# A change to a kernel

A Trainium2 kernel in raw Bass. Each change is traced through the code before it is run; then its result is given, and at the end why.

## The inputs

From the reference program:

~~~python
kernel_name = 'mk_xattn_seq_d2_seqx_r4_e37ab4'
~~~

The reference program's inputs, by name, type and shape:

~~~text
x: float32 [32, 128, 512]
ctx_2048: float32 [32, 128, 512]
mask_Bx1xSxS2_ff0: float32 [32, 1, 128, 128]
L0_xattn_w_qk: float32 [128, 128]
L0_xattn_w_v: float32 [128, 128]
L0_xattn_b_v: float32 [128]
L0_xattn_w_t: float32 [128, 128]
L0_xattn_b_t: float32 [128]
L1_xattn_Wq: float32 [512, 512]
L1_xattn_bq: float32 [512]
L1_xattn_Wk: float32 [512, 128]
L1_xattn_bk: float32 [128]
L1_xattn_Wv: float32 [512, 128]
L1_xattn_bv: float32 [128]
L1_xattn_Wo: float32 [512, 512]
L1_xattn_bo: float32 [512]
L1_xattn_gamma: float32 [512]
L1_xattn_beta: float32 [512]
~~~

## The kernel

This version passes the check below. Parts that the changes do not touch are left out, as marked.

~~~python
from contextlib import ExitStack
import numpy as np
import concourse.bass as bass
from concourse import mybir
F32 = mybir.dt.float32
F32R = mybir.dt.float32r
I32 = mybir.dt.int32
ALU = mybir.AluOpType
ACT = mybir.ActivationFunctionType
AX = mybir.AxisListType
P = 128
B = 32
PAIRS = B // 2
N = 512
KC = N // P
KV = 8
G = 4
# ... lines 18 to 25 left out
BW = P + 2
MROWS = 2 * G * 2
C_ID = 0
# ... lines 29 to 56 stand in the diff
    now = [n for n, s in uses if s in stages]
    before = [n for n, s in uses if s in stages_before]
    assert len(now) % slots == 0 and len(before) % slots == 0
    plan = {}
# ... lines 61 to 68 left out
def build_xattn(nc, x, ctx, mask, w_qk, w_v, w_t, b_t, Wq, Wk, Wv, Wo, bo, gamma, beta, columns, consts, out):
    es = ExitStack()
    with es:
        def sb(name, shape, dt=F32):
            return es.enter_context(nc.sbuf_tensor(name, shape, dt))
        def ps(name, shape):
            return es.enter_context(nc.psum_tensor(name, shape, F32))
        cst = sb("cst", [P, C_ALL])
        ident = cst[:, C_ID:C_ID + P]
        kvmask = cst[:, C_KVMASK:C_KVMASK + KV]
        ones_eo = cst[:, C_ONES:C_ONES + 4 * HD].rearrange("p (o c) -> p o c", o=2)
# ... lines 80 to 89 stand in the diff
        gram_h = sb("gram_h", [P, P], F32R)
        gram_l = sb("gram_l", [P, P], F32R)
        cw_h = sb("cw_h", [P, CW], F32R)
# ... lines 93 to 95 left out
        setup = att[:].rearrange("p a b n -> p (a b n)")
        cw_s = setup[:, 4 * N:4 * N + CW]
        wqk_s, wv_s, wt_s, wtT_s = (setup[:, 5 * N + n * P:5 * N + (n + 1) * P] for n in range(4))
# ... lines 99 to 136 left out
        qstack = sb("qstack", [P, KV // 2, 2, G, P], F32R)
        kstack = sb("kstack", [P, 2, KV, P], F32R)
        vts = sb("vts", [P, 2, P])
        v2 = sb("v2", [P, 2, KV, 2 * HD])
        qh = sb("qh", [P, 2, G, P], F32R)
        ql = sb("ql", [P, 2, G, P], F32R)
        maxima = sb("maxima", [P, 2, G * KV])
        mrow = sb("mrow", [P, 2, KV // 2, 2, 2 * G], F32R)
        mrep = sb("mrep", [2 * G * KV, G, P], F32R)
        prob = sb("prob", [P, KV, G * P])
# ... lines 147 to 161 left out
        SEMS = dict(
            xh_done=2, x_split=2, yh_done=2, y_split=2, kb_done=2, kp_done=1, ta_done=4, tv_done=2, xrb_done=2, gam_done=2, out_ready=2, ln_var=6, ln_step=13,
            z_ps=2, tva_ps=8, et_ps=2, k_ps=1, v_ps=1, vt_ps=2, en_ps=8, b_ps=4,
            q_ps=4, r_ps=2, mx_ps=16, m_ps=2, st_ps=16, den_ps=2, o_ps=2, wo_ps=2,
# ... lines 166 to 168 left out
            x2_done=2, x2l_done=2, etl_done=2, kl_done=1, ql_done=4, max_done=16, mrow_done=4, mrep_done=2, dinv_done=2,
            at_done=2, atl_done=2, res_done=2, bns_done=2, ln_sums=1, ln_guess=1,
        )
        sem = {k: es.enter_context(nc.semaphore(k)) for k in SEMS}
        x_in = es.enter_context(nc.semaphore("x_in"))
# ... lines 174 to 179 stand in the diff
        wqk_in = es.enter_context(nc.semaphore("wqk_in"))
        w0_in = es.enter_context(nc.semaphore("layer0_weights_in"))
        wkv_in = es.enter_context(nc.semaphore("wkv_in"))
        wq_in = es.enter_context(nc.semaphore("wq_in"))
        wo_in = es.enter_context(nc.semaphore("wo_in"))
        rows_in = es.enter_context(nc.semaphore("rows_in"))
        allmask_in = es.enter_context(nc.semaphore("allmask_in"))
        setup_pe = es.enter_context(nc.semaphore("setup_pe"))
        setup_dve = es.enter_context(nc.semaphore("setup_dve"))
        cw_ready = es.enter_context(nc.semaphore("cw_ready"))
        wkv_high = es.enter_context(nc.semaphore("wkv_high"))
        wkv_ready = es.enter_context(nc.semaphore("wkv_ready"))
        wq_high = es.enter_context(nc.semaphore("wq_high"))
        wq_ready = es.enter_context(nc.semaphore("wq_ready"))
        wo_high = es.enter_context(nc.semaphore("wo_high"))
        wo_ready = es.enter_context(nc.semaphore("wo_ready"))
        mask_sums_done = es.enter_context(nc.semaphore("mask_sums_done"))
        flag_marks = es.enter_context(nc.semaphore("flag_marks"))
        flag_ps = es.enter_context(nc.semaphore("flag_ps"))
        last_rows = es.enter_context(nc.semaphore("last_rows"))
        flag_ready = es.enter_context(nc.semaphore("flag_ready"))
        zeros_ready = es.enter_context(nc.semaphore("zeros_ready"))
        def wait(eng, name, pair, n):
            value = pair * SEMS[name] + (n + 1)
            if isinstance(value, int) and value <= 0:
                return
            eng.wait_ge(sem[name], value)
        RELEASE = {}
        for j in range(2):
# ... lines 209 to 212 left out
            RELEASE[f"m{j}"] = ("mrep_done", j, 2)
# ... lines 214 to 241 left out
        block = es.enter_context(nc.Block())
        @block.sync
        def _(sp):
            def load_x(pair):
                sp.dma_start(xs[:], x[bass.ts(pair, 2)].rearrange("b c n -> c b n")).then_inc(x_in, 16)
            def load_y(pair):
                sp.dma_start(ys[:], ctx[bass.ts(pair, 2)].rearrange("b c n -> c b n")).then_inc(y_in, 16)
            def load_mask(pair):
                sp.dma_start(mk[:], mask[bass.ts(pair, 2)].rearrange("b o l s -> l (b o) s")).then_inc(mask_in, 16)
            def store(pair, j):
                sp.dma_start(out[bass.ds(pair * 2 + j, 1)].rearrange("b l h -> l b h"),
                             outb[:, j:j + 1, :]).then_inc(out_sem[j], 16)
            def stack_q(q):
                wait(sp, "ql_done", q, G - 1)
                wait(sp, "st_ps", q - 1, 15)
                for p in range(KV // 2):
# ... lines 258 to 268 stand in the diff
                wait(sp, "st_ps", i - 1, 15)
                for p in range(KV // 2):
                    rows, heads = slice(32 * p, 32 * p + 32), slice(2 * p, 2 * p + 2)
                    for part, src in enumerate((kbh[rows, :, heads], kbh[rows, :, heads], kpl[rows])):
                        sp.dma_start(kstack[32 * part:32 * part + 32, :, heads].bitcast(F32),
                                     src.bitcast(F32)).then_inc(kstack_in, 16)
            def iteration(i, load_next, s1, s2, s3, setup=False):
                if load_next:
                    wait(sp, "x_split", i, 1)
                    load_x(i + 1)
                if setup:
                    sp.dma_start(stage_w, Wq.rearrange("(k p) n -> p k n", p=P)).then_inc(wq_in, 16)
                    for dst, src in ((bo_b, bo), (gamma_b, gamma), (beta_b, beta)):
                        sp.dma_start(dst[:], src.partition_broadcast(P)).then_inc(rows_in, 16)
                    sp.wait_ge(mask_sums_done, 1)
# ... lines 284 to 290 stand in the diff
                            sp.wait_ge(last_rows, 3)
                        else:
                            wait(sp, "out_ready", i - 2, j)
                        store(i - 2, j)
                if s1:
                    if not isinstance(i, int) or i > 0:
# ... lines 297 to 306 stand in the diff
            load_x(0)
            sp.dma_start(cst[:], consts).then_inc(cst_in, 16)
            for dst, src in ((wt_s, w_t), (wv_s, w_v), (cols[:], columns),
                             (cb_s[:, A0:A0 + P], b_t.partition_broadcast(P))):
                sp.dma_start(dst, src).then_inc(w0_in, 16)
            load_y(0)
            sp.dma_start(stage_kv[:, 0], Wk.rearrange("(k p) n -> p k n", p=P)).then_inc(wkv_in, 16)
            sp.dma_start(stage_kv[:, 1], Wv.rearrange("(k p) n -> p k n", p=P)).then_inc(wkv_in, 16)
            sp.dma_start(all_masks, mask.rearrange("b o l s -> (b o l s)").rearrange("(p f) -> p f", p=P)
                         ).then_inc(allmask_in, 16)
            iteration(0, True, True, False, False, setup=True)
            iteration(1, True, True, True, False)
            iteration(2, True, True, True, True)
            with sp.Fori(3, PAIRS - 1) as i:
# ... lines 321 to 324 left out
            for j in range(2):
                sp.wait_ge(out_sem[j], 16 * PAIRS)
        @block.gpsimd
        def _(pool):
            one_col = ones_eo[:, 0, 0:1].broadcast_to([P, N])
# ... lines 330 to 338 left out
            def split_y(i, j):
# ... lines 340 to 342 left out
                nc.gpsimd.tensor_tensor(yh[:, j], ys[:, j], one_col, ALU.mult).then_inc(sem["yh_done"], 1)
                wait(pool, "yh_done", i, j)
                nc.gpsimd.tensor_tensor(yl[:, j], ys[:, j], yh[:, j].bitcast(F32), ALU.subtract
# ... lines 346 to 352 stand in the diff
                                            kvmask.unsqueeze(2).broadcast_to(shape), ALU.mult
                                            ).then_inc(sem["kb_done"], 1)
                shape = [P, 2, 2, P]
                nc.gpsimd.tensor_tensor(kpl[:], kl[:].bitcast(F32).unsqueeze(2).broadcast_to(shape),
                                        parity.unsqueeze(1).unsqueeze(3).broadcast_to(shape), ALU.mult
                                        ).then_inc(sem["kp_done"], 1)
            def add_bias(i, j, h):
                wait(pool, "ta_raw", i, 4 * j + 2 * h + 1)
                part = ta[:, j, 2 * h:2 * h + 2]
                nc.gpsimd.tensor_tensor(part, part, cb_s[:].unsqueeze(1).broadcast_to([P, 2, CW]), ALU.add
                                        ).then_inc(sem["ta_done"], 1)
            def scale_values(i, j):
# ... lines 365 to 367 left out
                nc.gpsimd.tensor_tensor(part, part, rowinv[:, j].unsqueeze(2).broadcast_to([P, KC, BW]), ALU.mult
# ... lines 369 to 456 left out
        def _(pe):
            mm = nc.tensor.matmul
# ... lines 459 to 465 left out
            mm(outt[:, 0:P], b0_s.broadcast_to([P, P]), wtT_s, start=True, stop=True).then_inc(setup_pe, 1)
            pe.wait_ge(setup_dve, 3)
            def z_project(i, plan, j):
# ... lines 469 to 473 left out
                mm(o, gram_l[:], xh[:, j], start=False, stop=True).then_inc(sem["z_ps"], 1)
            def tva_project(i, plan, j, k):
# ... lines 476 to 481 left out
                mm(o[:, 0:X0], a, cw_l[:, 0:X0], start=False, stop=True).then_inc(sem["tva_ps"], 1)
            def energy(i, plan, j, n):
                name = f"en{j}{n}"
                if n == 0:
                    wait(pe, "zl_done", i, j)
                    wait(pe, "y_split", i, j)
                wait_slot(pe, plan, name, i)
                o = wide[:, slot(plan, name)]
                a, b = yh[:, j, bass.ts(n, P)], yl[:, j, bass.ts(n, P)]
                mm(o, a, zh[:, j], start=True, stop=False)
                mm(o, a, zl[:, j], start=False, stop=False)
                mm(o, b, zh[:, j], start=False, stop=True).then_inc(sem["en_ps"], 1)
            def attend(i, plan, j, h):
                name = f"b{j}{h}"
                if h == 0:
                    wait(pe, "tv_done", i, j)
                wait_slot(pe, plan, name, i)
                for half in range(2):
                    m = 2 * h + half
                    o = wide[:, slot(plan, name), half * 256:half * 256 + BW]
                    for n in range(KC):
                        last = mm(o, att[:, j, n, bass.ts(m, P)], ta[:, j, n, 0:BW], start=n == 0, stop=n == KC - 1)
                last.then_inc(sem["b_ps"], 1)
            def ctx_transpose(i, plan, j):
                name = f"et{j}"
                if j == 0:
                    pe.wait_ge(y_in, i * 16 + 16)
                wait_slot(pe, plan, name, i)
                for k in range(KC):
                    last = nc.tensor.transpose(gen[:, slot(plan, name), bass.ts(k, P)], ys[:, j, bass.ts(k, P)], ident)
                last.then_inc(sem["et_ps"], 1)
            def kv_project(i, plan, name, n, done):
                wait(pe, "etl_done", i, 1)
                wait_slot(pe, plan, name, i)
                o = gen[:, slot(plan, name), 0:2 * P]
                for k in range(KC):
                    mm(o, wkv_h[:, n, k], eth[:, k], start=k == 0, stop=False)
                    mm(o, wkv_h[:, n, k], etl[:, k], start=False, stop=False)
                    last = mm(o, wkv_l[:, n, k], eth[:, k], start=False, stop=k == KC - 1)
                last.then_inc(sem[done], 1)
# ... lines 522 to 526 left out
            def q_project(q, plan, i, g):
# ... lines 528 to 532 left out
                for k in range(KC):
                    mm(o, wq_h[:, k, g], x2h[:, k], start=k == 0, stop=False)
                    mm(o, wq_h[:, k, g], x2l[:, k], start=False, stop=False)
                    last = mm(o, wq_l[:, k, g], x2h[:, k], start=False, stop=k == KC - 1)
                last.then_inc(sem["q_ps"], 1)
            def residual_transpose(q, plan, i, j):
                name = f"r{j}"
                wait(pe, "x2_done", q, j)
                wait_slot(pe, plan, name, i)
                for k in range(KC):
                    last = nc.tensor.transpose(gen[:, slot(plan, name), bass.ts(k, P)], x2[:, k, j], ident)
                last.then_inc(sem["r_ps"], 1)
            def max_scores(q, plan, i, j, g, half, masked):
                name = f"mx{j}{g}{half}"
                if half == 0:
                    wait(pe, "ql_done", q, g)
                if g == 0 and half == 0:
                    wait(pe, "kb_done", q, j)
                wait_slot(pe, plan, name, i)
                o = wide[:, slot(plan, name)]
                last = mm(o, qh[:, j, g], kbh[:, j, 4 * half:4 * half + 4], start=True, stop=not masked)
                if masked:
                    last = mm(o, ident, mk[:, j].unsqueeze(1).broadcast_to([P, 4, P]), start=False, stop=True)
                last.then_inc(sem["mx_ps"], 1)
            def max_spread(q, plan, i, j):
                name = f"m{j}"
                wait(pe, "mrow_done", q, 2 * j + 1)
                wait_slot(pe, plan, name, i)
# ... lines 561 to 579 stand in the diff
            def weigh(q, j, dst, operand, done):
                wait(pe, "prob_done", q, 8 * j + 7)
                wait(pe, "at_done", q, j - 1)
                for odd in range(2):
                    for p in range(KV // 2):
                        last = mm(dst[32 * p:32 * p + 32, :], operand(2 * p + odd, odd), prob[:, 2 * p + odd],
                                  start=odd == 0, stop=odd == 1, tile_position=(0, 32 * p))
                last.then_inc(sem[done], 1)
            def denominators(q, j):
                weigh(q, j, den, lambda kv, odd: ones_eo[:, odd], "den_ps")
            def values(q, j):
                if j == 0:
                    wait(pe, "v2_done", q, 3)
                weigh(q, j, outt, lambda kv, odd: v2[:, j, kv], "o_ps")
            def out_project(q, plan, i, j):
                name = f"wo{j}"
                if isinstance(i, int) and i == 1 and j == 0:
# ... lines 597 to 600 left out
                for g in range(G):
                    mm(o, ath[:, g], wo_h[:, g], start=g == 0, stop=False)
                    mm(o, ath[:, g], wo_l[:, g], start=False, stop=False)
                    last = mm(o, atl[:, g], wo_h[:, g], start=False, stop=g == G - 1)
                last.then_inc(sem["wo_ps"], 1)
            def iteration(i, plan, s0, s1, s2, masked):
                q = i - 1
                def both_max_scores(j, g):
                    max_scores(q, plan, i, j, g, 0, masked)
                    max_scores(q, plan, i, j, g, 1, masked)
# ... lines 611 to 613 left out
                for n in range(3):
                    if s2:
                        q_project(q, plan, i, n)
                    if s1:
                        energy(i, plan, 0, n)
                    if s2 and n > 0:
                        both_max_scores(0, n - 1)
                if s2:
                    q_project(q, plan, i, 3)
                for g in range(2, G):
                    if s1:
                        tva_project(i, plan, 1, 2 * g - 4)
                        tva_project(i, plan, 1, 2 * g - 3)
                    if s2:
                        both_max_scores(0, g)
# ... lines 629 to 685 stand in the diff
            pe.wait_ge(cw_ready, 1)
            iteration(0, FIRST, True, True, False, False)
            pe.wait_ge(flag_marks, 1)
            mm(den[0:1, 0:1], flag_col[:, 0:1], ones_eo[:, 0, 0:1], start=True, stop=False)
            mm(den[0:1, 0:1], flag_col[:, 1:2], ones_eo[:, 0, 0:1], start=False, stop=True).then_inc(flag_ps, 1)
# ... lines 691 to 693 left out
            def rest(masked):
                if masked:
                    pe.wait_ge(mask_in, 16)
                iteration(1, SECOND, True, True, True, masked)
                with pe.Fori(2, PAIRS - 1) as i:
                    if masked:
                        pe.wait_ge(mask_in, i * 16)
                    iteration(i, FULL, True, True, True, masked)
                if masked:
                    pe.wait_ge(mask_in, (PAIRS - 1) * 16)
                iteration(PAIRS - 1, NEXT_TO_LAST, False, True, True, masked)
                if masked:
                    pe.wait_ge(mask_in, PAIRS * 16)
                iteration(PAIRS, LAST, False, False, True, masked)
# ... lines 708 to 712 left out
        def _(act):
# ... lines 714 to 718 left out
            def exp_energy(i, plan, j, n):
                wait(act, "negmax_done", i, 4 * j + n)
                wait(act, "b_ps", i - 1, 2 * j + 1)
                nc.scalar.activation(att[:, j, n], wide[:, slot(plan, f"en{j}{n}")], exp_f,
                                     bias=negmax[:, j, n:n + 1], accum_out=rowsum[:, j, n:n + 1]
                                     ).then_inc(sem["exp_done"], 1)
# ... lines 725 to 730 left out
            def ctx_high(i, plan, j):
                wait(act, "et_ps", i, j)
                wait(act, "q_ps", i - 1, 3)
                nc.scalar.activation(eth[:, :, j], gen[:, slot(plan, f"et{j}")].rearrange("p (k s) -> p k s", k=KC),
                                     copy_f).then_inc(sem["eth_done"], 1)
            def k_high(i, plan):
                wait(act, "k_ps", i, 0)
                wait(act, "kb_done", i - 1, 1)
                nc.scalar.activation(kh[:], gen[:, slot(plan, "k"), 0:2 * P].rearrange("p (j s) -> p j s", j=2),
                                     ident_f, bias=bk_s).then_inc(sem["kh_done"], 1)
            def v_biased(i, plan):
                wait(act, "v_ps", i, 0)
                wait(act, "vt_ps", i - 1, 1)
                nc.scalar.activation(vts[:], gen[:, slot(plan, "v"), 0:2 * P].rearrange("p (j s) -> p j s", j=2),
                                     ident_f, bias=bv_s).then_inc(sem["vts_done"], 1)
# ... lines 746 to 753 left out
            def x2_high(i, j):
                wait(act, "x2_done", i, j)
                wait(act, "v_ps", i, 0)
                nc.scalar.activation(x2h[:, :, j], x2[:, :, j], copy_f).then_inc(sem["x2h_done"], 1)
            def q_high(q, plan, g):
                wait(act, "q_ps", q, g)
                wait(act, "st_ps", q - 1, 15)
                nc.scalar.activation(qh[:, :, g], gen[:, slot(plan, f"q{g}"), 0:2 * P].rearrange("p (j l) -> p j l", j=2),
                                     ident_f, bias=bq_s[:, g:g + 1]).then_inc(sem["qh_done"], 1)
            def residual(q, plan, j):
                wait(act, "r_ps", q, j)
                wait(act, "nrm_done", q - 1, j)
                nc.scalar.activation(res[:, j], gen[:, slot(plan, f"r{j}")], copy_f).then_inc(sem["xr_done"], 1)
            def exp_scores(q, plan, j, kv):
                wait(act, "st_ps", q, 8 * j + kv)
                if kv == 0:
                    wait(act, "o_ps", q, j - 1)
                    if isinstance(q, int) and q == 0 and j == 0:
                        act.wait_ge(wo_ready, 1)
                nc.scalar.activation(prob[:, kv], wide[:, slot(plan, f"st{j}{kv}")], exp_f
                                     ).then_inc(sem["prob_done"], 1)
            def at_high(q, j):
                wait(act, "at_done", q, j)
                wait(act, "wo_ps", q, j - 1)
                nc.scalar.activation(ath[:], at[:].rearrange("p (g l) -> p g l", g=G), copy_f
                                     ).then_inc(sem["ath_done"], 1)
            def normalise(q, j):
                wait(act, "ln_step", q, 12)
                store_before = q * 16
                if not isinstance(store_before, int) or store_before > 0:
# ... lines 784 to 786 left out
            def sum_masks(half):
                act.wait_ge(allmask_in, 16)
                part = all_masks[:, half * B * P // 2:(half + 1) * B * P // 2]
                nc.scalar.activation(part, part, ACT.Abs, accum_out=mask_sums[:, half:half + 1]
                                     ).then_inc(mask_sums_done, 1)
            def iteration(i, plan, s0, s1, s2, s3, setup=False):
                q = i - 1
                if s2:
                    x2_high(q, 1)
# ... lines 796 to 798 left out
                for n in range(3):
                    if s2:
                        q_high(q, plan, n)
                    if s1:
                        exp_energy(i, plan, 0, n)
# ... lines 804 to 808 left out
                if s3:
                    normalise(i - 2, 0)
                    if s1 or s2:
# ... lines 812 to 853 stand in the diff
                if s1:
                    v_place(i, plan, 0)
                    v_place(i, plan, 1)
                if setup:
# ... lines 858 to 860 left out
                    sum_masks(1)
                    act.wait_ge(wo_in, 16)
# ... lines 863 to 870 stand in the diff
            iteration(0, FIRST, True, True, False, False, setup=True)
            iteration(1, SECOND, True, True, True, False)
# ... lines 873 to 879 left out
        def _(dve):
            tt, stt, cp = nc.vector.tensor_tensor, nc.vector.scalar_tensor_tensor, nc.vector.tensor_copy
# ... lines 882 to 886 left out
            cp(gram_h[:], gen[:, 0, 0:P]).then_inc(setup_dve, 1)
            cp(wtT_s, den[:, 0:P]).then_inc(setup_dve, 1)
# ... lines 889 to 891 left out
            cp(cw_s[:, X0:CW], ident)
            cp(cw_s[:, A0:X0], den[:, 0:P])
            dve.wait_ge(setup_pe, 2)
            cp(cb_s[:, 0:P], outt[:, 0:P])
            cp(cw_s[:, 0:P], wide[:, 0, 0:P]).then_inc(setup_dve, 1)
            dve.wait_ge(setup_dve, 4)
            cp(cw_h[:], cw_s).then_inc(setup_dve, 1)
# ... lines 899 to 908 stand in the diff
                tt(wkv_l[:], stage_kv, wkv_h[:].bitcast(F32), ALU.subtract).then_inc(wkv_ready, 1)
            def setup_query_weights():
# ... lines 911 to 927 left out
            def energy_max(i, plan, j, n):
                wait(dve, "en_ps", i, 4 * j + n)
                wait(dve, "exp_done", i - 1, 4 * j + n)
                nc.vector.tensor_reduce(negmax[:, j, n:n + 1], wide[:, slot(plan, f"en{j}{n}")],
                                        AX.X, ALU.max, negate=True).then_inc(sem["negmax_done"], 1)
            def row_inverse(i, j):
                wait(dve, "exp_done", i, 4 * j + 3)
                wait(dve, "tv_done", i - 1, j)
                nc.vector.reciprocal(rowinv[:, j], rowsum[:, j]).then_inc(sem["rowinv_done"], 1)
            def layer0_out(i, plan, j):
# ... lines 938 to 954 left out
            def x2_low(i, j):
                wait(dve, "x2h_done", i, j)
                wait(dve, "v_ps", i, 0)
                tt(x2l[:, :, j], x2[:, :, j], x2h[:, :, j].bitcast(F32), ALU.subtract).then_inc(sem["x2l_done"], 1)
            def ctx_low(i, plan, j):
                wait(dve, "eth_done", i, j)
                wait(dve, "q_ps", i - 1, 3)
                tt(etl[:, :, j], gen[:, slot(plan, f"et{j}")].rearrange("p (k s) -> p k s", k=KC),
                   eth[:, :, j].bitcast(F32), ALU.subtract).then_inc(sem["etl_done"], 1)
            def k_low(i, plan):
                wait(dve, "kh_done", i, 0)
                wait(dve, "kp_done", i - 1, 0)
                stt(kl[:], gen[:, slot(plan, "k"), 0:2 * P].rearrange("p (j s) -> p j s", j=2), bk_s,
                    kh[:].bitcast(F32), ALU.add, ALU.subtract).then_inc(sem["kl_done"], 1)
            def q_low(q, plan, g):
                wait(dve, "qh_done", q, g)
                wait(dve, "st_ps", q - 1, 15)
                stt(ql[:, :, g], gen[:, slot(plan, f"q{g}"), 0:2 * P].rearrange("p (j l) -> p j l", j=2),
                    bq_s[:, g:g + 1], qh[:, :, g].bitcast(F32), ALU.add, ALU.subtract).then_inc(sem["ql_done"], 1)
            def score_max(q, plan, j, g, half):
                wait(dve, "mx_ps", q, 8 * j + 2 * g + half)
                if g == 0 and half == 0:
                    wait(dve, "mrow_done", q - 1, 2 * j + 1)
                at_head = g * KV + 4 * half
                nc.vector.tensor_reduce(maxima[:, j, at_head:at_head + 4],
                                        wide[:, slot(plan, f"mx{j}{g}{half}")].rearrange("p (b s) -> p b s", s=P),
                                        AX.X, ALU.max, negate=True).then_inc(sem["max_done"], 1)
            def max_split(q, j):
# ... lines 983 to 986 left out
                cp(high, heads).then_inc(sem["mrow_done"], 1)
                wait(dve, "mrow_done", q, 2 * j)
# ... lines 989 to 995 stand in the diff
                wait(dve, "den_ps", q, j)
                wait(dve, "atl_done", q + j - 1, 1 - j)
# ... lines 998 to 1007 left out
            def residual_add(q, plan, j):
                wait(dve, "wo_ps", q, j)
                wait(dve, "xrb_done", q, j)
                tt(res[:, j], gen[:, slot(plan, f"wo{j}")], res[:, j], ALU.add).then_inc(sem["res_done"], 1)
            def row_statistics(q, j):
                wait(dve, "res_done", q, j)
                wait(dve, "ln_var", q - 1, 5)
                nc.vector.bn_stats(bns[:, j], res[:, j]).then_inc(sem["bns_done"], 1)
# ... lines 1016 to 1019 left out
            def finish_last_rows():
# ... lines 1021 to 1025 left out
                dve.wait_ge(last_rows, 1)
                tt(outb[:, 1], outb[:, 1], gamma_b[:], ALU.mult).then_inc(last_rows, 1)
                dve.wait_ge(last_rows, 2)
# ... lines 1029 to 1037 stand in the diff
                    residual_add(i - 2, FULL, 1)
                    row_statistics(i - 2, 1)
                for n in range(3):
                    if s2:
                        q_low(q, plan, n)
                    if s1:
                        energy_max(i, plan, 0, n)
# ... lines 1045 to 1092 stand in the diff
                if s2:
# ... lines 1094 to 1106 stand in the diff
            setup_flag_value()
            iteration(1, SECOND, True, True, True, False)
            iteration(2, FULL, True, True, True, True)
# ... lines 1110 to 1115 left out
def shape_constants():
    c = np.zeros((P, C_ALL), np.float32)
    c[:, C_ID:C_ID + P] = np.eye(P)
    for k in range(KV):
        c[HD * k:HD * (k + 1), C_KVMASK + k] = 1.0
        c[HD * k:HD * (k + 1), C_ODD + k % 2] = 1.0
# ... lines 1122 to 1125 left out
    for pair in range(KV // 2):
        for part in range(2):
            for g in range(G):
# ... lines 1129 to 1135 stand in the diff
def kernel(x, ctx_2048, mask_Bx1xSxS2_ff0, L0_xattn_w_qk, L0_xattn_w_v, L0_xattn_b_v, L0_xattn_w_t, L0_xattn_b_t,
           L1_xattn_Wq, L1_xattn_bq, L1_xattn_Wk, L1_xattn_bk, L1_xattn_Wv, L1_xattn_bv, L1_xattn_Wo, L1_xattn_bo,
           L1_xattn_gamma, L1_xattn_beta):
    import concourse.bacc as bacc
    from concourse.bass_utils import run_bass_kernel_spmd
    wq = np.asarray(L1_xattn_Wq).reshape(N, KV, G, HD).transpose(0, 2, 1, 3).reshape(N, N)
    wo = np.asarray(L1_xattn_Wo).reshape(KV, G, HD, N).transpose(1, 0, 2, 3).reshape(N, N)
    bq = np.asarray(L1_xattn_bq).reshape(KV, G, HD).transpose(0, 2, 1).reshape(P, G)
# ... lines 1144 to 1157 left out
~~~

## The check

Each version is built for the chip and then run in the instruction-level simulator with its race detector on. The run must end, and the outputs must be finite and agree with the reference within bounds. A version can fail by a data race, a semaphore race, a deadlock, NaN or inf, wrong values, a read of memory that it has not written, or a refusal by the build. The simulator fills memory that was never written with NaN and refuses most reads of bytes that still belong to an earlier tile.

## Change 1, to the kernel above

~~~diff
--- before.py
+++ after.py
@@ -29,28 +29,28 @@
 C_KVMASK = C_ID + P
 C_ONES = C_KVMASK + KV
 C_GMASK = C_ONES + 2 * 2 * HD
-C_SEL = C_GMASK + G
-C_ODD = C_SEL + KV
+C_ODD = C_GMASK + G
 C_MODD = C_ODD + 2
 C_LN = C_MODD + 2
 LN_CONSTANTS = (1.0 / N, LN_EPS, 0.25, -0.5, 1.5)
 C_ALL = C_LN + len(LN_CONSTANTS)
 GEN_USES = (
     [(f"q{g}", 2) for g in range(G)]
-    + [("m0", 2), ("r0", 2), ("r1", 2), ("m1", 2)]
-    + [("et0", 1), ("et1", 1), ("wo0", 2), ("k", 1), ("v", 1), ("z0", 0), ("z1", 0)]
-    + [("vt0", 1), ("vt1", 1), ("wo1", 2)]
+    + [("et0", 1), ("et1", 1), ("m0", 2), ("r0", 2), ("r1", 2)]
+    + [("k", 1), ("v", 1), ("m1", 2)]
+    + [("z0", 0), ("z1", 0), ("wo0", 2), ("vt0", 1), ("vt1", 1), ("wo1", 2)]
 )
 WIDE_USES = (
     [(f"tva0{k}", 1) for k in range(KC)]
     + [("en00", 1), ("en01", 1), ("mx000", 2), ("mx001", 2), ("en02", 1), ("mx010", 2), ("mx011", 2)]
     + [("tva10", 1), ("tva11", 1), ("mx020", 2), ("mx021", 2), ("tva12", 1), ("tva13", 1)]
-    + [("mx030", 2), ("mx031", 2), ("en03", 1), ("en10", 1), ("mx100", 2), ("mx101", 2)]
-    + [u for kv in range(6) for u in ((f"st0{kv}", 2), (f"mx1{(kv + 2) // 2}{kv % 2}", 2))]
-    + [("st06", 2), ("st07", 2)]
-    + [("en11", 1)] + [(f"st1{kv}", 2) for kv in range(4)]
-    + [("en12", 1), ("en13", 1)] + [(f"st1{kv}", 2) for kv in range(4, KV)]
-    + [(f"b{j}{h}", 1) for j in range(2) for h in range(2)]
+    + [("mx030", 2), ("mx031", 2), ("en03", 1), ("en10", 1)]
+    + [("mx100", 2), ("mx101", 2), ("mx110", 2), ("mx111", 2)]
+    + [("st00", 2), ("st01", 2), ("en11", 1), ("mx120", 2), ("mx121", 2)]
+    + [("st02", 2), ("st03", 2), ("en12", 1), ("mx130", 2), ("mx131", 2)]
+    + [("st04", 2), ("st05", 2), ("en13", 1), ("st06", 2), ("st07", 2)]
+    + [(f"st1{kv}", 2) for kv in range(4)] + [("b00", 1), ("b01", 1)]
+    + [(f"st1{kv}", 2) for kv in range(4, KV)] + [("b10", 1), ("b11", 1)]
 )
 GEN_SLOTS, WIDE_SLOTS = 2, 4
 def ring(uses, slots, stages, stages_before):
@@ -80,10 +80,8 @@
         gmask = cst[0:64, C_GMASK:C_GMASK + G]
         parity = cst[:, C_ODD:C_ODD + 2]
         row_parity = cst[96:96 + MROWS, C_MODD:C_MODD + 2]
-        sel_f = cst[0:64, C_SEL:C_SEL + KV]
         per_n, ln_eps, quarter, minus_half, three_halves = (
             cst[:, c:c + 1].broadcast_to([P, 2]) for c in range(C_LN, C_ALL))
-        sel = sb("sel", [2 * G * KV, KV], F32R)
         ident_r = sb("ident_r", [P, P], F32R)
         cols = sb("cols", [P, G + 3])
         bq_raw, bk_s, bv_s, b0_s = cols[:, 0:G], cols[:, G:G + 1], cols[:, G + 1:G + 2], cols[:, G + 2:G + 3]
@@ -174,6 +172,7 @@
         y_in = es.enter_context(nc.semaphore("y_in"))
         mask_in = es.enter_context(nc.semaphore("mask_in"))
         qstack_in = [es.enter_context(nc.semaphore(f"qstack_in{p}")) for p in range(KV // 2)]
+        maxrow_in = [[es.enter_context(nc.semaphore(f"maxrow_in{j}{p}")) for p in range(KV // 2)] for j in range(2)]
         kstack_in = es.enter_context(nc.semaphore("kstack_in"))
         out_sem = [es.enter_context(nc.semaphore(f"out_done{j}")) for j in range(2)]
         cst_in = es.enter_context(nc.semaphore("constants_in"))
@@ -258,11 +257,11 @@
                     for part, src in enumerate((qh, ql, qh)):
                         sp.dma_start(qstack[32 * part:32 * part + 32, p].bitcast(F32),
                                      src[32 * p:32 * p + 32].bitcast(F32)).then_inc(qstack_in[p], 16)
-            def stack_maxima(q):
-                wait(sp, "mrep_done", q, 1)
+            def stack_maxima(q, j):
+                wait(sp, "mrep_done", q, j)
                 for p in range(KV // 2):
-                    sp.dma_start(qstack[96:96 + MROWS, p, 1].bitcast(F32),
-                                 mrep[MROWS * p:MROWS * (p + 1)].bitcast(F32)).then_inc(qstack_in[p], 16)
+                    sp.dma_start(qstack[96:96 + MROWS, p, j].bitcast(F32),
+                                 mrep[MROWS * p:MROWS * (p + 1)].bitcast(F32)).then_inc(maxrow_in[j][p], 16)
             def stack_k(i):
                 wait(sp, "kb_done", i, 1)
                 wait(sp, "kp_done", i, 0)
@@ -284,7 +283,13 @@
                     sp.dma_start(stage_o, Wo.rearrange("(g p) n -> p g n", g=G)).then_inc(wo_in, 16)
                 if s2:
                     stack_q(i - 1)
-                    stack_maxima(i - 1)
+                    stack_maxima(i - 1, 0)
+                if load_next:
+                    wait(sp, "y_split", i, 1)
+                    wait(sp, "et_ps", i, 1)
+                    load_y(i + 1)
+                if s2:
+                    stack_maxima(i - 1, 1)
                 if s3:
                     for j in range(2):
                         if j == 1 and isinstance(i, int) and i == PAIRS + 1:
@@ -297,10 +302,6 @@
                         sp.wait_ge(mask_in, i * 16)
                     wait(sp, "st_ps", i - 1, 15)
                     load_mask(i)
-                if load_next:
-                    wait(sp, "y_split", i, 1)
-                    wait(sp, "et_ps", i, 1)
-                    load_y(i + 1)
                 if s1:
                     stack_k(i)
             sp.dma_start(wqk_s, w_qk).then_inc(wqk_in, 16)
@@ -346,7 +347,8 @@
                                         ).then_inc(sem["y_split"], 1)
             def spread_k(i):
                 wait(pool, "kl_done", i, 0)
-                wait(pool, "st_ps", i - 1, 15)
+                wait(pool, "mx_ps", i - 1, 15)
+                wait(pool, "st_ps", i - 1, 0)
                 for j in range(2):
                     shape = [P, KV, P]
                     nc.gpsimd.tensor_tensor(kbh[:, j], kh[:, j].bitcast(F32).unsqueeze(1).broadcast_to(shape),
@@ -561,19 +563,16 @@
                 mm(gen[0:64, slot(plan, name)], mrow[:, j].rearrange("p a t m -> p (a t m)"), ident_r[:].unsqueeze(1).broadcast_to([P, G, P]), start=True, stop=True).then_inc(sem["m_ps"], 1)
             def scores(q, plan, i, j, kv, masked):
                 name = f"st{j}{kv}"
-                if kv == 0:
-                    wait(pe, "mrep_done", q, j)
                 if j == 0 and kv == 0:
                     pe.wait_ge(kstack_in, (q + 1) * 16 * 3 * (KV // 2))
                 if kv % 2 == 0:
-                    pe.wait_ge(qstack_in[kv // 2], q * 16 * 4 + 16 * (3 + j))
+                    if j == 0:
+                        pe.wait_ge(qstack_in[kv // 2], (q + 1) * 16 * 3)
+                    pe.wait_ge(maxrow_in[j][kv // 2], (q + 1) * 16)
                 wait_slot(pe, plan, name, i)
                 o = wide[:, slot(plan, name)]
-                rows = 96 + j * MROWS
-                last = mm(o, kstack[0:rows, j, kv], qstack[0:rows, kv // 2, j], start=True, stop=j == 1 and not masked)
-                if j == 0:
-                    last = mm(o, sel[:, kv:kv + 1].broadcast_to([2 * G * KV, P]), mrep[:], start=False,
-                              stop=not masked)
+                rows = 96 + MROWS
+                last = mm(o, kstack[0:rows, j, kv], qstack[0:rows, kv // 2, j], start=True, stop=not masked)
                 if masked:
                     last = mm(o, mk[:, j], ident.unsqueeze(1).broadcast_to([P, G, P]), start=False, stop=True)
                 last.then_inc(sem["st_ps"], 1)
@@ -629,57 +628,64 @@
                 if s1:
                     energy(i, plan, 0, 3)
                     energy(i, plan, 1, 0)
+                    ctx_transpose(i, plan, 0)
+                    ctx_transpose(i, plan, 1)
                 if s2:
                     max_spread(q, plan, i, 0)
+                    both_max_scores(1, 0)
+                    both_max_scores(1, 1)
                     residual_transpose(q, plan, i, 0)
-                    both_max_scores(1, 0)
-                    for kv in range(6):
-                        scores(q, plan, i, 0, kv, masked)
-                        if kv == 0:
-                            residual_transpose(q, plan, i, 1)
-                        max_scores(q, plan, i, 1, (kv + 2) // 2, kv % 2, masked)
+                    residual_transpose(q, plan, i, 1)
+                    scores(q, plan, i, 0, 0, masked)
+                    scores(q, plan, i, 0, 1, masked)
+                if s1:
+                    energy(i, plan, 1, 1)
+                if s2:
+                    both_max_scores(1, 2)
+                if s1:
+                    if isinstance(i, int) and i == 0:
+                        pe.wait_ge(wkv_ready, 1)
+                    kv_project(i, plan, "k", 0, "k_ps")
+                if s2:
+                    scores(q, plan, i, 0, 2, masked)
+                    scores(q, plan, i, 0, 3, masked)
+                if s1:
+                    energy(i, plan, 1, 2)
+                if s2:
+                    both_max_scores(1, 3)
+                if s1:
+                    kv_project(i, plan, "v", 1, "v_ps")
+                if s2:
+                    scores(q, plan, i, 0, 4, masked)
+                    scores(q, plan, i, 0, 5, masked)
+                if s1:
+                    energy(i, plan, 1, 3)
+                if s2:
+                    max_spread(q, plan, i, 1)
                     scores(q, plan, i, 0, 6, masked)
                     scores(q, plan, i, 0, 7, masked)
-                if s1:
-                    energy(i, plan, 1, 1)
-                if s2:
-                    max_spread(q, plan, i, 1)
                     denominators(q, 0)
                     values(q, 0)
                     for kv in range(4):
                         scores(q, plan, i, 1, kv, masked)
                 if s1:
-                    ctx_transpose(i, plan, 0)
-                    ctx_transpose(i, plan, 1)
-                    energy(i, plan, 1, 2)
-                    energy(i, plan, 1, 3)
-                if s2:
-                    scores(q, plan, i, 1, 4, masked)
-                    scores(q, plan, i, 1, 5, masked)
-                    if s1:
-                        out_project(q, plan, i, 0)
-                    scores(q, plan, i, 1, 6, masked)
-                    scores(q, plan, i, 1, 7, masked)
-                if s1:
-                    if isinstance(i, int) and i == 0:
-                        pe.wait_ge(wkv_ready, 1)
-                    kv_project(i, plan, "k", 0, "k_ps")
-                    kv_project(i, plan, "v", 1, "v_ps")
-                if s2:
-                    denominators(q, 1)
+                    attend(i, plan, 0, 0)
+                    attend(i, plan, 0, 1)
+                if s2:
+                    for kv in range(4, KV):
+                        scores(q, plan, i, 1, kv, masked)
                 if s0:
                     z_project(i, plan, 0)
                     z_project(i, plan, 1)
                 if s2:
+                    out_project(q, plan, i, 0)
+                    denominators(q, 1)
                     values(q, 1)
-                    if not s1:
-                        out_project(q, plan, i, 0)
                 if s1:
                     v_transpose(i, plan, 0)
                     v_transpose(i, plan, 1)
-                    for j in range(2):
-                        attend(i, plan, j, 0)
-                        attend(i, plan, j, 1)
+                    attend(i, plan, 1, 0)
+                    attend(i, plan, 1, 1)
                 if s2:
                     out_project(q, plan, i, 1)
             iteration(-1, START, True, False, False, False)
@@ -812,42 +818,41 @@
                         normalise(i - 2, 1)
                 if s1:
                     exp_energy(i, plan, 0, 3)
+                    exp_energy(i, plan, 1, 0)
+                    ctx_high(i, plan, 0)
+                    ctx_high(i, plan, 1)
                 if s2:
                     residual(q, plan, 0)
-                if s1:
-                    exp_energy(i, plan, 1, 0)
-                if s2:
+                    residual(q, plan, 1)
                     exp_scores(q, plan, 0, 0)
-                    residual(q, plan, 1)
-                    for kv in range(1, KV):
-                        exp_scores(q, plan, 0, kv)
+                    exp_scores(q, plan, 0, 1)
                 if s1:
                     exp_energy(i, plan, 1, 1)
-                if s2:
+                if setup:
+                    sum_masks(0)
+                if s1:
+                    k_high(i, plan)
+                if s2:
+                    exp_scores(q, plan, 0, 2)
+                    exp_scores(q, plan, 0, 3)
+                if s1:
+                    exp_energy(i, plan, 1, 2)
+                    v_biased(i, plan)
+                if s2:
+                    exp_scores(q, plan, 0, 4)
+                    exp_scores(q, plan, 0, 5)
+                if s1:
+                    exp_energy(i, plan, 1, 3)
+                if s2:
+                    exp_scores(q, plan, 0, 6)
+                    exp_scores(q, plan, 0, 7)
                     for kv in range(4):
                         exp_scores(q, plan, 1, kv)
-                if s1:
-                    ctx_high(i, plan, 0)
-                if s2 and s1:
                     at_high(q, 0)
-                if s1:
-                    ctx_high(i, plan, 1)
-                if s2:
-                    exp_scores(q, plan, 1, 4)
-                    exp_scores(q, plan, 1, 5)
-                if s1:
-                    exp_energy(i, plan, 1, 2)
-                    exp_energy(i, plan, 1, 3)
-                if s2:
-                    exp_scores(q, plan, 1, 6)
-                    exp_scores(q, plan, 1, 7)
-                if s2 and not s1:
-                    at_high(q, 0)
-                if setup:
-                    sum_masks(0)
-                if s1:
-                    k_high(i, plan)
-                    v_biased(i, plan)
+                    for kv in range(4, KV):
+                        exp_scores(q, plan, 1, kv)
+                if s1:
+                    x2_high(i, 0)
                 if s0:
                     z_high(i, plan, 0)
                     z_high(i, plan, 1)
@@ -863,8 +868,6 @@
                     nc.scalar.activation(wo_h[:], stage_o, copy_f).then_inc(wo_high, 1)
                 if s2:
                     at_high(q, 1)
-                if s1:
-                    x2_high(i, 0)
             act.wait_ge(w0_in, 16 * 4)
             act.wait_ge(zeros_ready, 1)
             iteration(-1, START, True, False, False, False)
@@ -899,10 +902,10 @@
             dve.wait_ge(setup_dve, 5)
             tt(cw_l[:], cw_s, cw_h[:].bitcast(F32), ALU.subtract).then_inc(cw_ready, 1)
             def setup_kv_weights():
-                cp(sel[:], sel_f)
                 cp(ident_r[:], ident)
-                cp(kstack[96:96 + MROWS, 1].rearrange("m (p o) s -> m p o s", o=2),
-                   row_parity.unsqueeze(1).unsqueeze(3).broadcast_to([MROWS, KV // 2, 2, P]))
+                for j in range(2):
+                    cp(kstack[96:96 + MROWS, j].rearrange("m (p o) s -> m p o s", o=2),
+                       row_parity.unsqueeze(1).unsqueeze(3).broadcast_to([MROWS, KV // 2, 2, P]))
                 dve.wait_ge(wkv_in, 16 * 2)
                 cp(wkv_h[:], stage_kv).then_inc(wkv_high, 1)
                 dve.wait_ge(wkv_high, 1)
@@ -989,7 +992,11 @@
                 tt(low, heads, high.bitcast(F32), ALU.subtract).then_inc(sem["mrow_done"], 1)
             def max_rows(q, plan, j):
                 wait(dve, "m_ps", q, j)
-                wait(dve, "st_ps", q, 8 * j - 1)
+                if j == 0:
+                    wait(dve, "st_ps", q - 1, 15)
+                else:
+                    for p in range(KV // 2):
+                        dve.wait_ge(maxrow_in[0][p], (q + 1) * 16)
                 tt(mrep[:], gen[0:64, slot(plan, f"m{j}")].rearrange("p (g l) -> p g l", g=G),
                    gmask.unsqueeze(2).broadcast_to([64, G, P]), ALU.mult).then_inc(sem["mrep_done"], 1)
             def inverse_denominators(q, j):
@@ -1029,9 +1036,9 @@
                 tt(outb[:, 1], outb[:, 1], beta_b[:], ALU.add).then_inc(last_rows, 1)
             def iteration(i, plan, s0, s1, s2, s3, setup=False):
                 q = i - 1
-                def both_score_max(g):
-                    score_max(q, plan, 0, g, 0)
-                    score_max(q, plan, 0, g, 1)
+                def both_score_max(j, g):
+                    score_max(q, plan, j, g, 0)
+                    score_max(q, plan, j, g, 1)
                 if s2:
                     x2_low(q, 1)
                 if s3:
@@ -1045,48 +1052,55 @@
                     if s3 and n == 0:
                         root_guess(i - 2)
                     if s2 and n > 0:
-                        both_score_max(n - 1)
+                        both_score_max(0, n - 1)
                 if s2:
                     q_low(q, plan, 3)
-                    both_score_max(2)
-                    both_score_max(3)
+                    both_score_max(0, 2)
+                    both_score_max(0, 3)
                     max_split(q, 0)
                 if s1:
                     energy_max(i, plan, 0, 3)
+                    energy_max(i, plan, 1, 0)
                 if s2:
                     max_rows(q, plan, 0)
                 if s1:
-                    energy_max(i, plan, 1, 0)
-                if s1:
                     row_inverse(i, 0)
-                if s2:
-                    for kv in range(KV):
-                        score_max(q, plan, 1, kv // 2, kv % 2)
+                    ctx_low(i, plan, 0)
+                if s2:
+                    both_score_max(1, 0)
+                if s1:
+                    ctx_low(i, plan, 1)
+                if s2:
+                    both_score_max(1, 1)
+                if s1:
+                    energy_max(i, plan, 1, 1)
+                if s2:
+                    both_score_max(1, 2)
+                if s1:
+                    k_low(i, plan)
+                    energy_max(i, plan, 1, 2)
+                if s2:
+                    both_score_max(1, 3)
                     max_split(q, 1)
                 if s1:
-                    energy_max(i, plan, 1, 1)
+                    energy_max(i, plan, 1, 3)
                 if s2:
                     max_rows(q, plan, 1)
+                if s1:
+                    row_inverse(i, 1)
                 if s2:
                     inverse_denominators(q, 0)
                     weigh_out(q, 0)
-                if s1:
-                    ctx_low(i, plan, 0)
-                if s2:
                     at_low(q, 0)
                 if s1:
-                    energy_max(i, plan, 1, 2)
-                    energy_max(i, plan, 1, 3)
-                    ctx_low(i, plan, 1)
-                    row_inverse(i, 1)
-                if s2 and s1:
-                    residual_add(q, plan, 0)
-                    row_statistics(q, 0)
-                if s1:
-                    k_low(i, plan)
+                    layer0_out(i, plan, 0)
+                    x2_low(i, 0)
                 if s0:
                     z_low(i, plan, 0)
                     z_low(i, plan, 1)
+                if s2:
+                    residual_add(q, plan, 0)
+                    row_statistics(q, 0)
                 if setup:
                     setup_query_weights()
                     setup_flag_marks()
@@ -1094,13 +1108,8 @@
                     inverse_denominators(q, 1)
                     weigh_out(q, 1)
                     at_low(q, 1)
-                if s2 and not s1:
-                    residual_add(q, plan, 0)
-                    row_statistics(q, 0)
-                if s1:
-                    layer0_out(i, plan, 0)
+                if s1:
                     layer0_out(i, plan, 1)
-                    x2_low(i, 0)
             iteration(-1, START, True, False, False, False)
             setup_kv_weights()
             iteration(0, FIRST, True, True, False, False, setup=True)
@@ -1129,7 +1138,6 @@
                 for odd in range(2):
                     row = (part * G + g) * 2 + odd
                     c[pair * MROWS + row, C_GMASK + g] = 1.0
-                    c[pair * MROWS + row, C_SEL + 2 * pair + odd] = 1.0
                     c[3 * 32 + row, C_MODD + odd] = 1.0
     c[:, C_LN:C_ALL] = LN_CONSTANTS
     return c
~~~

### Trace

1. The hunks in order.
 - GEN_USES and WIDE_USES: reordered uses of the two PSUM rings; column C_SEL goes.
 - `sel_f`, `sel`: removed.
 - Semaphores: `maxrow_in[j][p]` added, eight of them.
 - SP `stack_maxima(q, j)`: per-j copy of `mrep` into `qstack[96:112, p, j]`.
 - SP iteration: `load_y` moves between the two `stack_maxima` calls.
 - Pool `spread_k`: waits on `mx_ps` 15 and `st_ps` 0 of the previous pair.
 - PE `scores`: waits on `qstack_in` and `maxrow_in`; 112 contraction rows for both j; the `sel` matmul goes.
 - PE iteration: new order.
 - ACT iteration: new order; `x2_high(i, 0)` earlier.
 - DVE setup: `kstack[96:112]` filled for both j.
 - DVE `max_rows`: new guards on `mrep`.
 - DVE iteration: new order.
 - Host constants: the C_SEL entries go.

2. Ring lengths. GEN: stage 2 has q0..q3, m0, r0, r1, m1, wo0, wo1 = 10; stage 1 has et0, et1, k, v, vt0, vt1 = 6; stage 0 has z0, z1 = 2. Every sum is even, so `assert len(now) % slots == 0` holds with 2 slots. WIDE: stage 1 has 8 tva + 8 en + 4 b = 20; stage 2 has 16 mx + 16 st = 32. All are multiples of 4. The asserts pass.

3. Does PE issue in ring order? PE's GEN order in a full iteration: q0 to q3, `ctx_transpose` et0, et1, `max_spread` m0, r0, r1, k, v, m1, z0, z1, wo0, vt0, vt1, wo1. This equals GEN_USES. WIDE: en03, en10, mx100 to mx111, st00, st01, en11, mx120, mx121, st02, st03, en12, mx130, mx131, st04, st05, en13, st06, st07, st10 to st13, b00, b01, st14 to st17, b10, b11. This equals WIDE_USES too.

4. The qstack counts. `stack_q` makes three DMAs per p, so `(q + 1) * 16 * 3` is the full count per pair. `maxrow_in[j][p]` gets one DMA per pair, so `(q + 1) * 16` is its full count. Each wait is for a full total, and the next pair's `stack_q` waits for `st_ps` 15 of the previous pair. The Trainium skill's DMA page says only the full 16 means that the data has landed; these waits meet that.

5. The mrep guard. For j == 0 DVE waits `st_ps(q - 1, 15)`, and the last scores of q-1 waited for the `maxrow_in[1]` copies, so those reads of `mrep` are over. For j == 1 it waits for all four `maxrow_in[0]`. Closed. The new rows of `kstack` for j = 0 are written in `setup_kv_weights` before DVE takes up iteration 0, and `stack_k` writes only rows 0 to 95.

6. `spread_k` weakened. kbh readers are the max matmuls (`mx_ps` 15) and the `stack_k` DMAs of pair i-1. `st_ps(i - 1, 0)` completes only after PE waited for `kstack_in` at its full total for that pair, so those DMAs have read kbh and kpl. Closed.

7. GEN slots in a full iteration, by position modulo 2: q0 0, q1 1, q2 0, q3 1, et0 0, et1 1, m0 0, r0 1, r1 0, k 1, v 0, m1 1. The body of `ring` is left out, but only two slots exist: whatever the assignment, m0 follows et0 and et1 and must take a slot that one of them used. Question: who frees that slot?

8. Readers of et0: ACT `ctx_high` (`eth_done`) and then DVE `ctx_low`, which waits for `eth_done` and reads `gen[:, slot(plan, f"et{j}")]`, ending with `then_inc(sem["etl_done"], 1)`. The RELEASE line of et is left out, but the last reader is `ctx_low`, so a correct release can only follow `etl_done`, as `wait_slot` for m needs.

9. DVE order in the new iteration: `energy_max(i, plan, 1, 0)`, then `max_rows(q, plan, 0)`, then `row_inverse(i, 0)`, then `ctx_low(i, plan, 0)`, and `ctx_low(i, plan, 1)` later still. `max_rows` opens with `wait(dve, "m_ps", q, j)`.

10. PE order: `energy(i, plan, 1, 0)`, `ctx_transpose` 0 and 1, then `max_spread(q, plan, i, 0)`, which calls `wait_slot(pe, plan, name, i)` before the matmul that increments `m_ps`.

11. By hand, iteration -1: no s1 and no s2, so neither et nor m is used. Iteration 0: s1 without s2, so there is no `max_rows`; DVE goes on from `energy_max(1, 0)` to `row_inverse` and both `ctx_low`, `etl_done` becomes 2, and k takes et0's slot. PE's order en11, k, en12, v, en13 matches ACT's exp11, `sum_masks(0)`, `k_high`, exp12, `v_biased`, exp13, and DVE's en11, `k_low`, en12, en13. Nothing sticks there.

12. Iteration 1 (SECOND, q = 0). PE reaches et0 once `y_in >= 32`; the y load for pair 1 was issued in SP's iteration 0, so this passes. q2 and q3 are freed by DVE's `q_low`. et0 and et1 are written. m0 in slot 0 needs `etl_done >= 1*2 + 1 = 3`. DVE has issued `energy_max(1, 1, 0)` and stands in `max_rows(0, plan, 0)` on `m_ps >= 1`. `m_ps` is 0, because m0's matmul has not been issued. `etl_done` is 2, because `ctx_low(1, 0)` lies behind `max_rows` in the same queue.

13. Can something else break the ring? The only increment of `m_ps` is in `max_spread`, and the only one of `etl_done` shown is in `ctx_low`. ACT runs `ctx_high` 0 and 1 and then stands in `residual` on `r_ps`, which PE gives only after m0. SP stands in `stack_maxima(0, 0)` on `mrep_done`. The Trainium skill's PSUM page gives VectorE as strict FIFO, and PE's matmuls start in program order, so neither engine steps past its wait. The earlier order did not have this: m0 followed q2, which `q_low` had freed before `max_rows`.

14. Remaining places. The same pair recurs in iteration 2 and the loop, with the same slots. With 112 rows for both j, `mrep` rows and `row_parity` stand at partitions 96 to 111, where j = 1 already had them. The `mrep` product that j = 0 used to take through `sel` now goes through qstack with the same mask. No wrong value follows from these lines.

15. Weighing: the cycle PE (m0 waits for `etl_done`) to DVE (`ctx_low` behind `max_rows`, which waits for `m_ps`) is certain on every schedule in iteration 1. Were the hidden release only `eth_done`, m0 would overwrite et0 before `ctx_low` reads it; that is much less likely, since the earlier ring also had later uses following et0 and had to guard that read. The forecast is a deadlock.

Verdict before the run: it deadlocks (chance of passing: 3 in 100).

### Result

The version deadlocked.

~~~text
DeadlockException: Deadlock detected!
simulate(): machine quiescent with 12 timeline(s) still parked — deadlock:
  Core 0: PE waits for DVE, DVE waits for PE.
  The program has branches, so an instruction said to be still to come may never run.
  Core 0: PE is stuck at I-2926 (Matmult, kernel.py:563): etl_done (Sem150) is 2 and must be >= 3. DVE I-5270 (TensorTensor, kernel.py:965) would add 1, but comes 4 instructions after I-5264, where DVE is stuck; 7 more instructions would add to it.
  Core 0: DVE is stuck at I-5264 (TensorTensor, kernel.py:1000): m_ps (Sem124) is 0 and must be >= 1. PE I-2926 (Matmult, kernel.py:563) would add 1, but PE is stuck at it; 7 more instructions would add to it.
  Core 0: PL is stuck at I-453 (TensorTensor, kernel.py:374): xr_done (Sem138) is 0 and must be >= 1. ACT I-4421 (Activation, kernel.py:772) would add 1, but ACT is stuck at it; 9 more instruct
~~~

## Trying a fix

Step 12 found this cycle. The message confirms it: PE at `m0` has `etl_done` 2 and needs 3; DVE in `max_rows` has `m_ps` 0 and needs 1. `ctx_low(i, plan, 0)` must precede `max_rows(q, plan, 0)`. The PL line is cut.

~~~diff
--- before.py
+++ after.py
@@ -1062,9 +1062,9 @@
                     energy_max(i, plan, 0, 3)
                     energy_max(i, plan, 1, 0)
+                    ctx_low(i, plan, 0)
                 if s2:
                     max_rows(q, plan, 0)
                 if s1:
                     row_inverse(i, 0)
-                    ctx_low(i, plan, 0)
                 if s2:
                     both_score_max(1, 0)
~~~

`ctx_low` 0 needs only et0 and `ctx_high` 0, both ahead of m0, so `etl_done` reaches 3. r0 needs 4; `ctx_low` 1 follows `both_score_max(1, 0)`, whose matmuls precede r0. Following both rings to wo1 shows no other cycle in printed code. Counts and space stay unchanged. The left-out Pool order, and setup buffers that may share bytes with the newly early `x2` work or the wider `kstack` fill, remain the risk. Chance of passing: 74 in 100.

The patched version passed the check.

The run confirms that the moved `ctx_low` ends the deadlock and that no second fault shows in the simulator; the patched version was not run on a chip. The patch is a cure. It keeps both new rings and gives up nothing that m0's slot did not already demand. "needs only et0 and `ctx_high` 0" is false: `ctx_low` also has `wait(dve, "q_ps", i - 1, 3)`, met before et0. The shared setup buffers and Pool order were guesses.

## Why change 1 failed

The rule comes from the kernel's slot reuse and issue order, with the Trainium skill's PSUM page for VectorE's strict FIFO queue: the last reader of a slot must not stand behind a wait on the result of the slot's next use. Before the change, m0 followed q2, and et0 came after m0, so `max_rows` ahead of `ctx_low` did no harm. A chip would hang on the same waits (not run).

The trace in hindsight. The cause and the outcome were both right. Steps 9, 10, 12 and 13 decided it and hold. Steps 7 and 8 rested on the left-out `ring` and RELEASE lines; the message settles the release in question, since PE waits for `etl_done` >= 3, the count of et0 in pair 1. That also closes step 15's doubt over a release at `eth_done`. The stand of SP in `stack_maxima` does not appear in the printed part of the message. No second fault was named, and the patched version showed none.

To carry over. When uses of a slot ring are reordered, find each use whose slot now has another previous holder. Check that the last reader of that holder does not stand, in its own in-order queue, behind a wait on the result of the use or of anything that the use's engine issues after it. Follow such waits through the other queues too.
